# A change to a kernel

A Trainium2 kernel in Tile for eight cores. Each change is traced through the code before it is run; then its result is given, and at the end why.

## The inputs

From the reference program:

~~~python
kernel_name = 'mk_macaron_d1_jaxref_r8_800db0'
~~~

The reference program's inputs, by name, type and shape, before any split over the cores:

~~~text
L0_attn_x: bfloat16 [1, 2048, 128]
L0_attn_Wq: bfloat16 [128, 128]
L0_attn_Wk: bfloat16 [128, 128]
L0_attn_Wv: bfloat16 [128, 128]
L0_attn_Wo: bfloat16 [128, 128]
L0_attn_gn_weight: bfloat16 [128]
L0_attn_gn_bias: bfloat16 [128]
L0_ffn_Wqkv: bfloat16 [6, 128, 3072]
L0_ffn_q_scale: bfloat16 [6, 64]
L0_ffn_k_scale: bfloat16 [6, 64]
L0_ffn_Wo: bfloat16 [6, 1024, 128]
L0_ffn_ln_g: bfloat16 [6, 128]
L0_ffn_ln_b: bfloat16 [6, 128]
L0_ffn_W1: bfloat16 [6, 128, 682]
L0_ffn_b1: bfloat16 [6, 682]
L0_ffn_W2: bfloat16 [6, 341, 128]
L0_ffn_b2: bfloat16 [6, 128]
~~~

## The kernel

This version passes the check below.

~~~python
import math
from contextlib import ExitStack
import ml_dtypes
import numpy as np
import concourse.bass as bass
import concourse.tile as tile
from concourse import mybir
F32 = mybir.dt.float32
BF = mybir.dt.bfloat16
ALU = mybir.AluOpType
ACT = mybir.ActivationFunctionType
AX = mybir.AxisListType
DEP = 6
OWN = 256
TK = 288
TX = 289
LNEXP = "natural_log_exp_and_others"
NEG = -1.0e30
def input_shard_spec():
    return {}
def _consts():
    bf = ml_dtypes.bfloat16
    half = np.arange(0, 64, 2, dtype=np.float64)
    inv = 1.0 / 10000.0 ** (half / 64)
    t = np.arange(TK, dtype=np.float64)
    ph = t[None, :] * inv[:, None]
    base = (half + 0.4 * 64) / (1.4 * 64)
    power = (t - 144) / 16.0
    sc = base[:, None] ** power[None, :]
    tabs = np.stack([np.cos(ph) * sc, np.sin(ph) * sc, np.cos(ph) / sc, np.sin(ph) / sc], 0)
    tabs = np.tile(tabs, (1, 4, 1)).transpose(1, 0, 2)
    c = {"tabs": tabs.astype(bf)}
    p = np.arange(128)
    ident = np.eye(128)
    c["ident"] = ident.astype(bf)
    c["identf"] = ident.astype(np.float32)
    c["cm"] = (ident - 1.0 / 128).astype(np.float32)
    c["cmb"] = c["cm"].astype(bf)
    c["mean"] = np.full((128, 128), 1.0 / 128).astype(bf)
    d2 = np.zeros((128, 32))
    for cc in range(32):
        d2[64 * (cc % 2) : 64 * (cc % 2) + 64, cc] = 1
    c["d2"] = d2.astype(bf)
    e2 = np.zeros((128, 2, 128))
    for h in range(4):
        e2[32 * h, h % 2, 0:64] = 1
        e2[32 * h + 1, h % 2, 64:128] = 1
    c["e2"] = e2.astype(bf)
    oh = np.zeros((128, 2, 32))
    eb = np.zeros((128, 2, 2, 128))
    for k in range(2):
        for pp in range(128):
            oh[pp, k, 4 * k + pp // 32] = 1
            for g in range(4):
                eb[32 * g + 4 * k + pp // 32, k, g % 2, pp] = 1
    c["oh"] = oh.astype(bf)
    c["eb"] = eb.astype(bf)
    r = np.arange(32)[:, None]
    j = (np.arange(128) % 64)[None, :]
    mb = np.where((j >= r) & (j <= r + 32), 0.0, NEG)
    c["mb"] = np.tile(mb, (4, 1)).astype(bf)
    ohq = np.tile(np.eye(32), (4, 8))
    c["ohq"] = ohq.astype(bf)
    onesrow = np.zeros((8, 128, 2, 162))
    onesrow[:, ::32] = 1
    onesrow[0, :, 0, 0:33] = 0
    c["onesrow"] = onesrow.astype(bf)
    m0 = np.stack([np.tile(mb, (4, 1))] * 8)
    m0[0, :, 0:32] = NEG
    c["m0"] = m0.astype(bf)
    fl = np.ones((8, 128, 1))
    fl[0] = 0
    c["flag"] = fl.astype(np.float32)
    gam = 1.0 - np.exp(np.linspace(math.log(1 / 32.0), math.log(1 / 512.0), 8))
    hp = p // 16
    gp = gam[hp]
    s = np.arange(128)
    D = np.zeros((128, 2, 8, 128))
    for h in range(8):
        d0 = s[None, :] - s[:, None]
        D[:, 0, h] = np.where(d0 >= 0, gam[h] ** np.maximum(d0, 0), 0)
        D[:, 1, h] = gam[h] ** (d0 + 128)
    c["dec"] = D.astype(bf)
    c["qdec"] = (gp[:, None] ** (np.arange(256)[None, :] + 1)).astype(bf)
    c["kdec"] = np.stack([gam[None, hp] ** (255 - (s[:, None] + 128 * k)) for k in range(2)], 1).astype(bf)
    hm = np.zeros((128, 8))
    hm[p, hp] = 1
    c["hm"] = hm.astype(np.float32)
    c["b16"] = (hm @ hm.T / (2048.0 * 16.0)).astype(np.float32)
    c["hrow"] = np.broadcast_to(hm.T[None], (128, 8, 128)).astype(bf)
    rw = np.zeros((8, 128, 8))
    for rk in range(8):
        for r2 in range(rk):
            rw[rk, :, r2] = gp ** (256 * (rk - 1 - r2))
    c["rw"] = rw.astype(np.float32)
    return c
class K:
    def __init__(self, tc, ins, outs, es, pid, safe):
        self.tc, self.ins, self.outs, self.pid, self.safe = tc, ins, outs, pid, safe
        self.nc = tc.nc
        ep = es.enter_context
        self.cp = ep(tc.tile_pool(name="cp" + "s" * safe, bufs=1))
        self.wp = ep(tc.tile_pool(name="wp" + "s" * safe, bufs=1))
        self.wk = ep(tc.tile_pool(name="wk" + "s" * safe, bufs=1))
        self.w1 = ep(tc.tile_pool(name="w1" + "s" * safe, bufs=1))
        self.st = ep(tc.tile_pool(name="st" + "s" * safe, bufs=1))
        self.w2 = ep(tc.tile_pool(name="w2" + "s" * safe, bufs=2))
        self.pm = ep(tc.tile_pool(name="pm" + "s" * safe, bufs=2, space=bass.MemoryType.PSUM))
        self.psim = ep(tc.tile_pool(name="psim" + "s" * safe, bufs=1, space=bass.MemoryType.PSUM))
        self.pre = None
        self.gelus = []
    def px(self, s, shape, dt=F32):
        return self.pm.tile(shape, dt, name=f"px{s}", tag=f"px{s}")
    def sb(self, i, shape, dt=F32):
        return self.psim.tile(shape, dt, name=f"S{i}", tag=f"S{i}")
    def load_consts(self):
        nc, cp = self.nc, self.cp
        pid = self.pid
        C = _consts()
        self.c = {}
        ins = self.ins
        x = ins["L0_attn_x"]
        xr = x[0]
        self.xin = cp.tile([128, 3, 128], BF, name="xin")
        ho = ((pid + 7) % 8) * 256 + 223
        nc.sync.dma_start(out=self.xin[0:33, 0, :], in_=xr[bass.ds(ho, 33), :])
        for i in range(2):
            nc.sync.dma_start(out=self.xin[:, 1 + i, :], in_=xr[bass.ds(pid * 256 + 128 * i, 128), :])
        percore = ("m0", "flag", "rw", "onesrow")
        order = ["ident", "cm", "mean", "flag", "tabs", "oh", "eb", "mb", "ohq", "d2", "e2", "m0", "onesrow", "cmb"]
        if self.safe:
            order.append("identf")
        rest = [k for k in C if k not in order]
        def ld(k):
            a = C[k]
            dt = F32 if a.dtype == np.float32 else BF
            d = nc.inline_tensor(a, name=f"c{int(self.safe)}_{k}")
            if k in percore:
                t = cp.tile(list(a.shape[1:]), dt, name="k_" + k)
                nc.sync.dma_start(out=t[:], in_=d[bass.ds(pid, 1)].rearrange("o p ... -> (o p) ..."))
            else:
                t = cp.tile(list(a.shape), dt, name="k_" + k)
                nc.sync.dma_start(out=t[:], in_=d[:])
            self.c[k] = t
        for k in order:
            ld(k)
        rows = cp.tile([44, 128], BF, name="rows")
        q = nc.scalar
        q.dma_start(out=rows[0:6, :], in_=ins["L0_ffn_ln_g"][:, :])
        q.dma_start(out=rows[6:12, :], in_=ins["L0_ffn_ln_b"][:, :])
        q.dma_start(out=rows[12:18, :], in_=ins["L0_ffn_ln_b"][:, :])
        q.dma_start(out=rows[18:19, :], in_=ins["L0_attn_gn_weight"][:].rearrange("(o f) -> o f", o=1))
        q.dma_start(out=rows[19:20, :], in_=ins["L0_attn_gn_bias"][:].rearrange("(o f) -> o f", o=1))
        for r in range(4):
            q.dma_start(out=rows[20:26, 32 * r : 32 * r + 32], in_=ins["L0_ffn_q_scale"][:, 0:32])
            q.dma_start(out=rows[26:32, 32 * r : 32 * r + 32], in_=ins["L0_ffn_q_scale"][:, 32:64])
            q.dma_start(out=rows[32:38, 32 * r : 32 * r + 32], in_=ins["L0_ffn_k_scale"][:, 0:32])
            q.dma_start(out=rows[38:44, 32 * r : 32 * r + 32], in_=ins["L0_ffn_k_scale"][:, 32:64])
        b2r = cp.tile([65, 2, 128], BF, name="b2r")
        b1r = cp.tile([65, 2, 2, 342], BF, name="b1r")
        nc.gpsimd.memset(b1r[:], 0.0)
        for l in range(DEP):
            pp = 32 * (l % 3)
            q.dma_start(
                out=b1r[pp : pp + 1, l // 3, :, 0:341], in_=ins["L0_ffn_b1"][l : l + 1, :].rearrange("o (t c) -> o t c", t=2)
            )
            q.dma_start(out=b2r[pp : pp + 1, l // 3, :], in_=ins["L0_ffn_b2"][l : l + 1, :])
        self.rest = [(ld, k) for k in rest]
        self.rows, self.b1r, self.b2r = rows, b1r, b2r
        self.eps = cp.tile([128, 1], F32, name="eps")
        nc.vector.memset(self.eps[:], 1e-5)
        self.seen = cp.tile([128, 256], F32, name="seen")
        nc.gpsimd.memset(self.seen[:], 0.0)
        self.ones1 = cp.tile([128, 1], F32, name="ones1")
        nc.vector.memset(self.ones1[:], 1.0)
        self.lnb = cp.tile([128, 1], F32, name="lnb")
        nc.vector.memset(self.lnb[:], 10.0 * math.log(2.0))
    def small_params(self):
        nc, cp = self.nc, self.cp
        ps = self.px(0, [128, 64], BF)
        nc.tensor.transpose(ps[:, 0:44], self.rows[:], self.c["ident"][0:44, 0:44])
        self.col = cp.tile([128, 44], F32, name="col")
        nc.vector.tensor_copy(self.col[:], ps[:, 0:44])
        self.lnbb = cp.tile([128, 6], BF, name="lnbb")
        nc.vector.tensor_copy(self.lnbb[:], ps[:, 6:12])
    def load_w(self, l):
        nc, ins = self.nc, self.ins
        W = {}
        W["qk"] = self.wp.tile([128, 2048], BF, name=f"wqk{l}")
        raw = self.st.tile([128, 2048], BF, name="wqkr", tag="wqkr")
        nc.sync.dma_start(out=raw[:], in_=ins["L0_ffn_Wqkv"][l, :, 0:2048])
        src = raw[:].rearrange("p (a h t d) -> p t a h d", a=8, h=4, t=2)
        dst = W["qk"][:].rearrange("p (a t h d) -> p t a h d", a=8, t=2, h=4)
        for t in range(2):
            eng = nc.gpsimd if l else nc.vector
            eng.tensor_copy(dst[:, t], src[:, t])
        W["v"] = self.st.tile([128, 1024], BF, name="wv", tag="wv")
        nc.sync.dma_start(out=W["v"][:], in_=ins["L0_ffn_Wqkv"][l, :, 2048:3072])
        W["o"] = self.st.tile([128, 8, 128], BF, name="wo", tag="wo")
        nc.sync.dma_start(out=W["o"][:], in_=ins["L0_ffn_Wo"][l].rearrange("(c p) f -> p c f", p=128))
        W["w1"] = self.wp.tile([128, 2, 342], BF, name=f"w1{l}")
        nc.gpsimd.memset(W["w1"][:, :, 341:342], 0.0)
        nc.sync.dma_start(out=W["w1"][:, :, 0:341], in_=ins["L0_ffn_W1"][l].rearrange("p (t c) -> p t c", t=2))
        W["w2"] = self.wp.tile([114, 3, 128], BF, name=f"w2{l}")
        nc.gpsimd.memset(W["w2"][:, 2, :], 0.0)
        nc.sync.dma_start(out=W["w2"][:, 0:2, :], in_=ins["L0_ffn_W2"][l, 0:228, :].rearrange("(c p) f -> p c f", p=114))
        nc.sync.dma_start(out=W["w2"][0:113, 2, :], in_=ins["L0_ffn_W2"][l, 228:341, :])
        return W
    def tables(self, l, W):
        nc = self.nc
        tabs = self.c["tabs"]
        t8 = self.wp.tile([128, 2, 2, 2, TK], BF, name=f"t8{l}")
        for k in range(2):
            ca, sb_ = 20 + 12 * k + l, 26 + 12 * k + l
            for i, (tab, col, neg) in enumerate(((0, ca, 1.0), (1, sb_, -1.0), (0, sb_, 1.0), (1, ca, 1.0))):
                nc.gpsimd.tensor_scalar(
                    t8[:, k, i % 2, i // 2, :], tabs[:, 2 * k + tab, :], self.col[:, col : col + 1], neg, ALU.mult, ALU.mult
                )
        W["t8"] = t8
    def prep_a(self, l, W, late=None):
        nc = self.nc
        pt = self.px(1, [128, 1024], BF)
        for p in range(8):
            nc.tensor.transpose(pt[:, 128 * p : 128 * p + 128], W["v"][:, 128 * p : 128 * p + 128], self.c["ident"][:])
        wvt = self.w1.tile([128, 1024], BF, name="wvt", tag="wvt")
        e = [nc.scalar.activation(wvt[:], pt[:], ACT.Copy)]
        b0 = 32 * (l % 3)
        one = self.c["onesrow"][b0 : b0 + 1, 1, 0:1]
        for u in range(2):
            pl = self.px(u, [128, 342])
            o, br = pl[b0 : b0 + 1, :], self.b1r[b0 : b0 + 1, l // 3, u, :]
            nc.tensor.matmul(
                o, lhsT=self.lnbb[:, l : l + 1], rhs=W["w1"][:, u, :], start=True, stop=False, tile_position=(0, b0),
                skip_group_check=True,
            )
            nc.tensor.matmul(o, lhsT=one, rhs=br, start=False, stop=True, tile_position=(b0, b0), skip_group_check=True)
            e.append(nc.scalar.activation(br, o, ACT.Copy))
        if late is not None:
            for i in e:
                self.after(i, late)
        i = (nc.gpsimd if l else nc.vector).tensor_scalar(W["w1"][:], W["w1"][:], self.col[:, l : l + 1], None, ALU.mult)
        if l:
            self.after(i, self.came)
        W["vt"] = wvt
    def prep_b(self, l, W, late=None):
        nc = self.nc
        wvt = W["vt"]
        M = self.wp.tile([128, 16, 128], BF, name=f"M{l}")
        for half in range(2):
            for e in range(2):
                pmm = self.px(e, [128, 512])
                for i in range(4):
                    p = 4 * half + i
                    mm = nc.tensor.matmul(
                        pmm[:, 128 * i : 128 * i + 128],
                        lhsT=wvt[64 * e : 64 * e + 64, 128 * p : 128 * p + 128],
                        rhs=W["o"][64 * e : 64 * e + 64, p, :],
                        start=True, stop=True, tile_position=(64 * e, 0),
                    )
                    if late is not None:
                        self.after(mm, self.w2mm)
                dst = M[:].rearrange("p (a b) f -> p b a f", b=2)[:, e, 4 * half : 4 * half + 4, :]
                src = pmm[:].rearrange("p (a f) -> p a f", f=128)
                if e and late is None:
                    nc.vector.tensor_copy(dst, src)
                else:
                    i = nc.scalar.activation(dst, src, ACT.Copy)
                    if late is not None:
                        self.after(i, late)
        W["M"] = M
    def lnexp(self):
        if self.pre is not None and not self.gelus:
            return
        i = self.nc.scalar.preload_act_table_set(LNEXP)
        for g in self.gelus:
            self.after(i, g)
        self.pre, self.gelus = i, []
    def after(self, i, j):
        self.tc.add_manual_dep(
            i.ins, j.ins.name, mybir.DependencyInfo(mybir.DependencyClass.NoSync, mybir.DependencyReason.DATA), reason="order"
        )
    def sync(self, i, j):
        self.tc.add_manual_dep(
            i.ins, j.ins.name, mybir.DependencyInfo(mybir.DependencyClass.Sync, mybir.DependencyReason.DATA), reason="group"
        )
    def tact(self, *a, **k):
        i = self.nc.scalar.activation(*a, **k)
        if self.pre is not None:
            self.after(i, self.pre)
        return i
    def ln_rstd(self, s, xc, n, rstd):
        nc = self.nc
        sq = self.wk.tile([128, TX], BF, name="lnsq", tag=f"lnsq{s}")
        nc.scalar.activation(sq[:, 0:n], xc[:, 0:n], ACT.Square)
        var = self.px(s, [128, n])
        nc.tensor.matmul(var[:], lhsT=self.c["mean"][:], rhs=sq[:, 0:n], start=True, stop=True)
        self.tact(var[:], var[:], ACT.Ln, bias=self.eps[:])
        return self.tact(rstd[:, 0:n], var[:], ACT.Exp, scale=-0.5)
    def ln_full(self, s, x, dst):
        nc = self.nc
        n = x.shape[1]
        xc = self.px(s, [128, n])
        nc.tensor.matmul(xc[:], lhsT=self.c["cm"][:], rhs=x, start=True, stop=True)
        rstd = self.w1.tile([128, TX], F32, name="rstd", tag=f"rstd{s}")
        self.ln_rstd(s, xc, n, rstd)
        nc.vector.tensor_tensor(dst, xc[:], rstd[:, 0:n], ALU.mult)
    NK = (160, 128)
    K0 = (0, 160)
    XH = (34, 2)
    def attn(self, W):
        nc, c = self.nc, self.c
        X = self.X
        wq = W["qk"][:].rearrange("p (k g t m) -> p k g t m", k=2, g=4, t=2)
        t8 = W["t8"]
        xs = self.w2.tile([128, TK], BF, name="xs", tag="xs")
        KR = self.wk.tile([128, 2, 4, TK], BF, name="KR", tag="KR")
        d = [dict(), dict()]
        banks = {(0, 1): ("S0", "S1", "S2"), (1, 1): ("S3", "px1"), (1, 0): ("S0", "S1"), (0, 0): ("S2", "S3")}
        def shift(s):
            n, k0 = self.NK[s], self.K0[s]
            nc.vector.tensor_copy(xs[0:64, k0 : k0 + n], X[s][0:64, 2 : 2 + n])
            nc.vector.tensor_copy(xs[64:128, k0 : k0 + n], X[s][64:128, 1 : 1 + n])
        def keysT(s):
            px = self.px(s, [128, 2, 128], BF)
            for i in range(4):
                nc.tensor.transpose(
                    px[64 * (i % 2) : 64 * (i % 2) + 64, i // 2, :], xs[:, 128 * s + 32 * i : 128 * s + 32 * i + 64], c["ident"][:],
                    tile_position=(0, 64 * (i % 2)),
                )
            Xw = self.wk.tile([128, 2, 128], BF, name="Xw", tag=f"Xw{s}")
            nc.vector.tensor_copy(Xw[:], px[:])
            d[s]["Xw"] = Xw
        def span(s, k):
            return (self.K0[s], self.NK[s]) if k else (32 + 128 * s, 128)
        def proj(s, k):
            p0, n = span(s, k)
            qb = self.wk.tile([128, 8, n], BF, name="qb", tag=f"qb{s}{k}")
            sq = self.wk.tile([128, 8, n], BF, name="sq", tag=f"sq{s}{k}")
            if k:
                d[s]["ss"] = self.px(s, [128, self.NK[s]])
            per = 512 // n
            for b, tag in enumerate(banks[s, k]):
                cs = list(range(per * b, min(8, per * b + per)))
                ps = (self.pm if tag[0] == "p" else self.psim).tile([128, len(cs), n], F32, name=tag, tag=tag)
                for j, cc in enumerate(cs):
                    nc.tensor.matmul(ps[:, j, :], lhsT=wq[:, k, cc % 4, cc // 4], rhs=xs[:, p0 : p0 + n], start=True, stop=True)
                nc.scalar.activation(qb[:, cs[0] : cs[-1] + 1, :], ps[:], ACT.Copy)
            d[s]["qb", k], d[s]["sq", k] = qb, sq
        def squares(s, k):
            p0, n = span(s, k)
            qb, sq, ss = d[s]["qb", k], d[s]["sq", k], d[s]["ss"]
            for t in range(2):
                sl = slice(4 * t, 4 * t + 4)
                if k:
                    nc.scalar.activation(sq[:, sl, :], qb[:, sl, :], ACT.Square)
                else:
                    (nc.vector if s else nc.gpsimd).tensor_tensor(sq[:, sl, :], qb[:, sl, :], qb[:, sl, :], ALU.mult)
                for g in range(4):
                    o = self.NK[s] - n
                    mm = nc.tensor.matmul(
                        ss[32 * g : 32 * g + 32, o : o + n], lhsT=c["oh"][:, k, :], rhs=sq[:, 4 * t + g, :],
                        start=(k == 1 and t == 0), stop=(k == 0 and t == 1), tile_position=(0, 32 * g), skip_group_check=True,
                    )
                    if s == 0 and k == 0:
                        self.after(mm, d[1]["pb", 0])
        def rot(s, k):
            p0, n = span(s, k)
            qb = d[s]["qb", k][:].rearrange("p (t g) n -> p t g n", t=2)
            if k:
                ma = KR[:, :, :, p0 : p0 + n]
            else:
                QR = self.wk.tile([128, 2, 4, 128], BF, name="QR", tag=f"QR{s}")
                d[s]["QR"] = QR
                ma = QR[:]
            mb = self.w1.tile([128, 2, 4, n], BF, name="mb", tag=f"mb{s}{k}")
            shp = [128, 2, 4, n]
            nc.vector.tensor_tensor(ma, qb, t8[:, k, 0, :, p0 : p0 + n].unsqueeze(2).to_broadcast(shp), ALU.mult)
            nc.vector.tensor_tensor(mb[:], qb[:, ::-1], t8[:, k, 1, :, p0 : p0 + n].unsqueeze(2).to_broadcast(shp), ALU.mult)
            e0 = nc.vector if s == 0 and k == 0 else nc.gpsimd
            e1 = nc.gpsimd if s == 0 and k == 1 else nc.vector
            for t, eng in ((0, e0), (1, e1)):
                eng.tensor_tensor(ma[:, t], ma[:, t], mb[:, t], ALU.add)
            d[s]["ma", k] = ma
        def rnorm(s, ks):
            n = self.NK[s]
            sc = self.w2.tile([128, n], F32, name="ssc", tag=f"ssc{s}")
            nc.vector.tensor_scalar(sc[:], d[s]["ss"][:], 1e-24, None, ALU.max)
            self.tact(sc[:], sc[:], ACT.Ln, scale=float(2.0**20))
            rT = self.w2.tile([128, n], BF, name="rT", tag=f"rT{s}")
            self.tact(rT[:], sc[:], ACT.Exp, scale=-0.5, bias=self.lnb[:])
            for k in ks:
                d[s]["rT", k] = rT
        def norm(s, k):
            p0, n = span(s, k)
            o = self.NK[s] - n
            rT, ma = d[s]["rT", k], d[s]["ma", k]
            bcs = self.wk.tile([128, 4, n], BF, name="bcs", tag=f"bcs{s}{k}")
            pb = [self.px(s, [128, 2, n]) for _ in range(2)]
            for j in range(2):
                for b in range(2):
                    r = slice(64 * b, 64 * b + 64)
                    d[s]["pb", k] = nc.tensor.matmul(
                        pb[b][:, j, :], lhsT=c["eb"][r, k, j, :], rhs=rT[r, o : o + n], start=True, stop=True,
                        tile_position=(64 * b, 0),
                    )
            for b in range(2):
                nc.scalar.activation(bcs[:, 2 * b : 2 * b + 2, :], pb[b][:], ACT.Copy)
            nc.vector.tensor_tensor(ma, ma, bcs[:].unsqueeze(1).to_broadcast([128, 2, 4, n]), ALU.mult)
        def sim(s):
            S = [self.sb(h, [128, 256]) for h in range(4)]
            for wi in range(2):
                for h in range(4):
                    r = slice(32 * h, 32 * h + 32)
                    i = nc.tensor.matmul(
                        S[h][:, 128 * wi : 128 * wi + 128], lhsT=c["m0" if s == 0 and wi == 0 else "mb"][r, :], rhs=c["ohq"][r, 0:128],
                        start=(wi == 0), stop=False, tile_position=(32 * h, 0), skip_group_check=True,
                    )
                    if "exp" in d[1 - s]:
                        self.sync(i, d[1 - s]["exp"])
            d[s]["S"] = S
        def sim2(s, wi, behind=None):
            QR, S = d[s]["QR"], d[s]["S"]
            for wi in (wi,):
                for g in range(4):
                    for t in range(2):
                        for par in range(2):
                            i = 2 * wi + par
                            for h in range(4):
                                r = slice(32 * h, 32 * h + 32)
                                o = 128 * wi + 32 * g
                                kk = 128 * s + 32 * i
                                mm = nc.tensor.matmul(
                                    S[h][64 * par : 64 * par + 64, o : o + 32],
                                    lhsT=KR[r, t, g, kk : kk + 64], rhs=QR[r, t, g, 32 * i : 32 * i + 32],
                                    start=False, stop=(t == 1), tile_position=(32 * h, 64 * par), skip_group_check=True,
                                )
                                if behind is not None:
                                    self.after(mm, behind)
                                    behind = None
            return mm
        def soft(s):
            S = d[s]["S"]
            P = self.wk.tile([128, 4, 256], BF, name="P", tag=f"P{s}")
            den = self.px(s, [128, 256])
            for h in range(4):
                e = self.tact(P[:, h, :], self.less_max(s, S[h]) if self.safe else S[h][:], ACT.Exp, scale=8.0)
            d[s]["exp"] = e
            for h in range(4):
                i = nc.tensor.matmul(
                    den[32 * h : 32 * h + 32, :], lhsT=c["d2"][:], rhs=P[:, h, :], start=True, stop=True, tile_position=(0, 32 * h)
                )
                self.sync(i, e)
            d[s]["den"] = i
            ld = self.wk.tile([128, 256], F32, name="ld", tag=f"ld{s}")
            self.tact(ld[:], den[:], ACT.Ln)
            rd = self.wk.tile([128, 256], BF, name="rd", tag=f"rd{s}")
            d[s]["rdi"] = self.tact(rd[:], ld[:], ACT.Exp, scale=-1.0)
            nc.gpsimd.tensor_tensor(ld[:], ld[:], ld[:], ALU.mult)
            nc.gpsimd.tensor_tensor(self.seen[:], self.seen[:], ld[:], ALU.add)
            d[s].update(P=P, rd=rd)
        def spread(s, behind=None):
            rd = d[s]["rd"]
            pd = [self.px(s, [128, 2, 256]) for _ in range(2)]
            for i in range(2):
                for h2 in range(2):
                    r = slice(64 * h2, 64 * h2 + 64)
                    mm = nc.tensor.matmul(
                        pd[h2][:, i, :], lhsT=c["e2"][r, i, :], rhs=rd[r, :], start=True, stop=True, tile_position=(64 * h2, 0)
                    )
                    if behind is not None:
                        self.after(mm, behind)
                        behind = None
            d[s].update(pd=pd, spread=mm)
            return mm
        def pnorm(s):
            P, pd = d[s]["P"], d[s]["pd"]
            for h2 in range(2):
                nc.vector.tensor_tensor(P[:, 2 * h2 : 2 * h2 + 2, :], P[:, 2 * h2 : 2 * h2 + 2, :], pd[h2][:], ALU.mult)
        def pv(s):
            P, Xw = d[s]["P"], d[s]["Xw"]
            U = self.wk.tile([128, 4, 4, 4, 32], BF, name="U", tag=f"U{s}")
            for wi in range(2):
                for par in range(2):
                    r = slice(64 * par, 64 * par + 64)
                    pu = self.sb(2 * wi + par, [128, 4, 128])
                    mm = nc.tensor.matmul(
                        pu[:], lhsT=Xw[r, wi, :], rhs=P[r, :, 128 * wi : 128 * wi + 128], start=True, stop=True,
                        tile_position=(64 * par, 0),
                    )
                    if s:
                        self.after(mm, d[0]["den"])
                    dst = U[:, 2 * wi + par].rearrange("p h g q -> p h (g q)")
                    if par:
                        nc.vector.tensor_copy(dst, pu[:])
                    else:
                        self.uevac = nc.scalar.activation(dst, pu[:], ACT.Copy)
                        if s and wi:
                            self.after(self.uevac, d[0]["rdi"])
            d[s]["U"] = U
        def mout(s):
            U = d[s]["U"]
            po = self.px(s, [128, 4, 32])
            for g in range(4):
                for h in range(4):
                    mm = nc.tensor.matmul(
                        po[:], lhsT=W["M"][:, 4 * g + h, :], rhs=U[:, :, h, g, :],
                        start=(h == 0 and g == 0), stop=(h == 3 and g == 3),
                    )
                    if s:
                        self.after(mm, d[0]["spread"])
            own = X[s][:, self.XH[s] : self.XH[s] + 128]
            nc.vector.tensor_tensor(own, po[:].rearrange("p a b -> p (a b)"), own, ALU.add)
        shift(0)
        proj(0, 1)
        shift(1)
        proj(1, 1)
        squares(0, 1)
        rot(0, 1)
        proj(1, 0)
        rnorm(0, (1,))
        squares(1, 1)
        rot(1, 1)
        squares(1, 0)
        rnorm(1, (0, 1))
        norm(0, 1)
        proj(0, 0)
        rot(1, 0)
        norm(1, 1)
        norm(1, 0)
        keysT(1)
        squares(0, 0)
        sim(1)
        sim2(1, 0)
        sim2(1, 1)
        rnorm(0, (0,))
        rot(0, 0)
        norm(0, 0)
        keysT(0)
        soft(1)
        sim(0)
        sim2(0, 1, spread(1, sim2(0, 0)))
        pnorm(1)
        soft(0)
        pv(1)
        spread(0)
        pnorm(0)
        pv(0)
        mout(1)
        self.recv()
        mout(0)
        nc.vector.tensor_copy(X[1][:, 0:2], X[0][:, 160:162])
    def recv(self):
        nc = self.nc
        hg = self.w2.tile([128, 8, 34], F32, name="hg", tag="hg")
        self.gather(hg, self.X[1][:, 96:130])
        src = hg[:, bass.ds((self.pid + 7) % 8, 1), :].rearrange("p o f -> p (o f)")
        self.came = nc.gpsimd.tensor_scalar(self.X[0][:, 0:34], src, self.c["flag"][:], None, ALU.mult)
    def ffn(self, W, l):
        nc, c, X = self.nc, self.c, self.X
        d = [None] * 4
        last = []
        def head(s):
            n = self.XH[s] + 127
            xs = self.w2.tile([128, n], BF, name="xs2", tag=f"xs2{s}")
            i0 = nc.vector.tensor_copy(xs[0:64, :], X[s][0:64, 1 : 1 + n])
            i1 = nc.vector.tensor_copy(xs[64:128, :], X[s][64:128, 0:n])
            if last:
                self.after(i0, last[0])
            last[:] = [i1]
            xc = self.px(s, [128, n])
            nc.tensor.matmul(xc[:], lhsT=c["cmb"][:], rhs=xs[:], start=True, stop=True)
            rstd = self.w1.tile([128, TX], F32, name="rstd", tag=f"rstd{s}")
            d[s + 2] = self.ln_rstd(s, xc, n, rstd)
            xn = self.wk.tile([128, n], BF, name="xn", tag=f"xn{s}")
            nc.vector.tensor_tensor(xn[:], xc[:], rstd[:, 0:n], ALU.mult)
            d[s] = xn
        def tail(s):
            n = self.XH[s] + 127
            xn = d[s]
            b0 = 32 * (l % 3)
            hh = self.wk.tile([114, 3, n], BF, name="hh", tag=f"hh{s}")
            pp = [None, None]
            for u in (1, 0):
                pp[u] = self.sb(2 * s + u, [114, 3, n])
                for i in range(3):
                    nc.tensor.matmul(
                        pp[u][:, i, :], lhsT=self.b1r[b0 : b0 + 1, l // 3, u, 114 * i : 114 * i + 114],
                        rhs=c["onesrow"][b0 : b0 + 1, s, 0:n], start=(i == 0), stop=False, tile_position=(b0, 0), skip_group_check=True,
                    )
            for u in (1, 0):
                for i in range(3):
                    nc.tensor.matmul(
                        pp[u][:, i, :], lhsT=W["w1"][:, u, 114 * i : 114 * i + 114], rhs=xn[:], start=False, stop=(i == 2),
                        skip_group_check=True,
                    )
            po = self.px(s, [128, n])
            nc.tensor.matmul(
                po[:], lhsT=self.b2r[b0 : b0 + 1, l // 3, :], rhs=c["onesrow"][b0 : b0 + 1, s, 0:n], start=True, stop=False,
                tile_position=(b0, 0), skip_group_check=True,
            )
            ge = self.wk.tile([114, 3, n], BF, name="ge", tag=f"ge{s}")
            gi = nc.scalar.activation(ge[:], pp[1][:], ACT.Gelu)
            for i in d[2:]:
                self.after(gi, i)
            self.gelus.append(gi)
            nc.vector.tensor_tensor(hh[:], pp[0][:], ge[:], ALU.mult)
            for i in range(3):
                self.w2mm = nc.tensor.matmul(po[:], lhsT=W["w2"][:, i, :], rhs=hh[:, i, :], start=False, stop=(i == 2), skip_group_check=True)
            xx = X[s][:, 1 : 1 + n]
            nc.vector.tensor_tensor(xx, po[:], xx, ALU.add)
        head(0)
        head(1)
        tail(0)
        tail(1)
    def retention(self, z, x1):
        nc, c, cp = self.nc, self.c, self.cp
        wt = self.wt
        qT = cp.tile([128, 256], BF, name="r_qT")
        kT = cp.tile([128, 256], BF, name="r_kT")
        pq = self.px(0, [128, 512])
        nc.tensor.matmul(pq[:, 0:256], lhsT=wt[:, 0, :], rhs=z[:], start=True, stop=True)
        nc.tensor.matmul(pq[:, 256:512], lhsT=wt[:, 1, :], rhs=z[:], start=True, stop=True)
        nc.scalar.activation(qT[:], pq[:, 0:256], ACT.Copy)
        nc.vector.tensor_copy(kT[:], pq[:, 256:512])
        kn = cp.tile([128, 2, 128], BF, name="r_kn")
        vn = cp.tile([128, 2, 128], BF, name="r_vn")
        for s in range(2):
            pk = self.px(1, [128, 256])
            nc.tensor.matmul(pk[:], lhsT=z[:, 128 * s : 128 * s + 128], rhs=wt[:, 1:3, :], start=True, stop=True)
            nc.vector.tensor_tensor(kn[:, s, :], pk[:, 0:128], c["kdec"][:, s, :], ALU.mult)
            nc.scalar.activation(vn[:, s, :], pk[:, 128:256], ACT.Copy)
        pS = self.px(0, [128, 128])
        for s in range(2):
            nc.tensor.matmul(pS[:], lhsT=kn[:, s, :], rhs=vn[:, s, :], start=(s == 0), stop=(s == 1))
        hmb = c["hm"][:].unsqueeze(2).to_broadcast([128, 8, 16])
        Sm = cp.tile([128, 8, 16], F32, name="r_Sm")
        nc.vector.tensor_tensor(Sm[:], pS[:].rearrange("p (h e) -> p h e", e=16), hmb, ALU.mult)
        Sl = cp.tile([128, 16], F32, name="r_Sl")
        nc.vector.tensor_reduce(Sl[:], Sm[:].rearrange("p h e -> p e h"), AX.X, ALU.add)
        Sg = cp.tile([128, 8, 16], F32, name="r_Sg")
        self.gather(Sg, Sl[:])
        vm = self.wk.tile([128, 2, 8, 128], BF, name="r_vm", tag="U0")
        for s in range(2):
            nc.vector.tensor_tensor(vm[:, s], c["hrow"][:], vn[:, s, :].unsqueeze(1).to_broadcast([128, 8, 128]), ALU.mult)
        qm = self.wk.tile([128, 8, 256], BF, name="r_qm", tag="U1")
        for h in range(8):
            nc.vector.tensor_scalar(qm[:, h, :], qT[:], c["hm"][:, h : h + 1], None, ALU.mult)
        py = self.psim.tile([128, 256], F32, name="py", tag="S0")
        A = [self.wk.tile([128, 8, 128], BF, name=f"r_A{i}", tag=("qb00", "qb10", "qb11")[i]) for i in range(3)]
        combos = [(0, 0, 0), (0, 1, 1), (1, 1, 0)]
        for i, (s, t, d) in enumerate(combos):
            for hh in range(2):
                pa = self.px(hh, [128, 512])
                nc.tensor.matmul(
                    pa[:], lhsT=kT[:, 128 * s : 128 * s + 128], rhs=qm[:, 4 * hh : 4 * hh + 4, 128 * t : 128 * t + 128],
                    start=True, stop=True,
                )
                nc.vector.tensor_tensor(
                    A[i][:, 4 * hh : 4 * hh + 4, :], pa[:].rearrange("p (h t) -> p h t", t=128),
                    c["dec"][:, d, 4 * hh : 4 * hh + 4, :], ALU.mult,
                )
        Sw = cp.tile([128, 8, 16], F32, name="r_Sw")
        nc.vector.tensor_tensor(Sw[:], Sg[:], c["rw"][:].unsqueeze(2).to_broadcast([128, 8, 16]), ALU.mult)
        Si = cp.tile([128, 16], F32, name="r_Si")
        nc.vector.tensor_reduce(Si[:], Sw[:].rearrange("p r e -> p e r"), AX.X, ALU.add)
        Sb = cp.tile([128, 8, 16], BF, name="r_Sb")
        nc.vector.tensor_tensor(Sb[:], hmb, Si[:].unsqueeze(1).to_broadcast([128, 8, 16]), ALU.mult)
        qd = cp.tile([128, 256], BF, name="r_qd")
        nc.vector.tensor_tensor(qd[:], qT[:], c["qdec"][:], ALU.mult)
        nc.tensor.matmul(py[:], lhsT=Sb[:].rearrange("p h e -> p (h e)"), rhs=qd[:], start=True, stop=False, skip_group_check=True)
        for i, (s, t, d) in enumerate(combos):
            for h in range(8):
                nc.tensor.matmul(
                    py[:, 128 * t : 128 * t + 128], lhsT=vm[:, s, h, :], rhs=A[i][:, h, :], start=False,
                    stop=(i == 2 and h == 7), skip_group_check=True,
                )
        y = cp.tile([128, 256], F32, name="r_y")
        ys = cp.tile([128, 256], F32, name="r_ys")
        st = cp.tile([128, 2], F32, name="r_st")
        nc.scalar.activation(y[:], py[:], ACT.Copy, accum_out=st[:, 0:1])
        nc.scalar.activation(ys[:], py[:], ACT.Square, accum_out=st[:, 1:2])
        sg = cp.tile([128, 8, 2], F32, name="r_sg")
        self.gather(sg, st[:])
        s2 = cp.tile([128, 2], F32, name="r_s2")
        nc.vector.tensor_reduce(s2[:], sg[:].rearrange("p r e -> p e r"), AX.X, ALU.add)
        pz = self.px(0, [128, 2])
        nc.tensor.matmul(pz[:], lhsT=c["b16"][:], rhs=s2[:], start=True, stop=True)
        mv = cp.tile([128, 8], F32, name="r_mv")
        nc.vector.tensor_copy(mv[:, 0:2], pz[:])
        nc.vector.tensor_tensor(mv[:, 2:3], mv[:, 0:1], mv[:, 0:1], ALU.mult)
        nc.vector.tensor_tensor(mv[:, 3:4], mv[:, 1:2], mv[:, 2:3], ALU.subtract)
        self.tact(mv[:, 4:5], mv[:, 3:4], ACT.Ln, bias=self.eps[:])
        self.tact(mv[:, 5:6], mv[:, 4:5], ACT.Exp, scale=-0.5)
        nc.vector.tensor_tensor(mv[:, 6:7], mv[:, 5:6], self.col[:, 18:19], ALU.mult)
        nc.vector.tensor_tensor(mv[:, 7:8], mv[:, 0:1], mv[:, 6:7], ALU.mult)
        nb = cp.tile([128, 1], F32, name="r_nb")
        nc.vector.tensor_tensor(nb[:], self.col[:, 19:20], mv[:, 7:8], ALU.subtract)
        yn = cp.tile([128, 256], BF, name="r_yn")
        nc.vector.tensor_scalar(yn[:], y[:], mv[:, 6:7], nb[:], ALU.mult, ALU.add)
        pr = self.px(1, [128, 256])
        nc.tensor.matmul(pr[:], lhsT=wt[:, 3, :], rhs=yn[:], start=True, stop=True)
        nc.vector.tensor_tensor(x1[:, 33:TX], pr[:], x1[:, 33:TX], ALU.add)
    def gather(self, dst, src):
        with self.tc.collective(replica_groups=[list(range(8))], shared_outs=[dst[:]], sems=1) as cc:
            (recv,) = cc.sems
            cc.remote_dma_broadcast_einops(dst[:], src, remote_sem=recv, repeat="R p f -> S p R f")
            cc.wait_inc(recv, 16, acquire=[dst[:]])
    def stack(self, Ws, first):
        for l in range(DEP):
            if first and l + 1 < DEP:
                Ws.append(self.load_w(l + 1))
            self.lnexp()
            if first and l == 0:
                self.tables(0, Ws[0])
            self.attn(Ws[l])
            if first and l + 1 < DEP:
                self.tables(l + 1, Ws[l + 1])
            if first and l == 1:
                self.late_loads()
            if first and l + 1 < DEP:
                self.prep_a(l + 1, Ws[l + 1], self.uevac)
            self.ffn(Ws[l], l)
            if first and l + 1 < DEP:
                self.lnexp()
                self.prep_b(l + 1, Ws[l + 1], self.pre)
    def split(self, x):
        nc = self.nc
        nc.vector.tensor_copy(self.X[0][:, 1:162], x[:, 0:161])
        nc.vector.tensor_copy(self.X[1][:, 1:130], x[:, 160:TX])
    def halo(self, x):
        nc = self.nc
        hg = self.w2.tile([128, 8, 33], F32, name="hg33", tag="hg")
        snd = self.w2.tile([128, 33], F32, name="snd33", tag="snd")
        nc.vector.tensor_copy(snd[:], x[:, TX - 33 : TX])
        self.gather(hg, snd[:])
        src = hg[:, bass.ds((self.pid + 7) % 8, 1), :].rearrange("p o f -> p (o f)")
        nc.vector.tensor_scalar(x[:, 0:33], src, self.c["flag"][:], None, ALU.mult)
    def less_max(self, s, S):
        nc = self.nc
        idf = self.c["identf"]
        a = self.wk.tile([128, 256], F32, name="sfa", tag="sfa")
        nc.vector.tensor_copy(a[:], S[:])
        for wi in range(2):
            cs = slice(128 * wi, 128 * wi + 128)
            pt = self.px(s, [128, 128])
            nc.tensor.transpose(pt[:], a[:, cs], idf[:])
            m = self.wk.tile([128, 2], F32, name="sfm", tag="sfm")
            nc.vector.tensor_reduce(m[:], pt[:].rearrange("c (w k) -> c w k", w=2), AX.X, ALU.max)
            mw = self.wk.tile([128, 2, 64], F32, name="sfw", tag="sfw")
            nc.vector.tensor_copy(mw[:], m[:].unsqueeze(2).to_broadcast([128, 2, 64]))
            pm = self.px(s, [128, 128])
            nc.tensor.transpose(pm[:], mw[:].rearrange("c w k -> c (w k)"), idf[:])
            nc.vector.tensor_tensor(a[:, cs], a[:, cs], pm[:], ALU.subtract)
        return a[:]
    def late_loads(self):
        nc, cp = self.nc, self.cp
        for f, k in self.rest:
            f(k)
        wr = cp.tile([128, 4, 128], BF, name="wr")
        for i, k in enumerate("qkvo"):
            nc.sync.dma_start(out=wr[:, i, :], in_=self.ins["L0_attn_W" + k][:, :])
        pw = self.px(0, [128, 4, 128], BF)
        for i in range(4):
            nc.tensor.transpose(pw[:, i, :], wr[:, i, :], self.c["ident"][:])
        self.wt = cp.tile([128, 4, 128], BF, name="wt")
        nc.vector.tensor_copy(self.wt[:], pw[:])
    def merge(self, x0):
        nc = self.nc
        for i in range(2):
            o = x0[:, 33 + 128 * i : 161 + 128 * i]
            nc.vector.scalar_tensor_tensor(o, self.X[i][:, self.XH[i] : self.XH[i] + 128], 0.5, o, ALU.mult, ALU.add)
    def run(self, flag):
        nc, cp = self.nc, self.cp
        self.load_consts()
        c = self.c
        Ws = [self.load_w(0)]
        self.small_params()
        x0 = cp.tile([128, TX], F32, name="x0")
        x = cp.tile([128, TX], F32, name="x")
        self.X = [cp.tile([128, 34 + 128], F32, name="xA"), cp.tile([128, 2 + 128], F32, name="xB")]
        for t in self.X:
            nc.gpsimd.memset(t[:], 0.0)
        px = self.px(0, [128, 512], BF)
        nc.tensor.transpose(px[:, 0:33], self.xin[0:33, 0, :], c["ident"][0:33, 0:33])
        for i in range(2):
            nc.tensor.transpose(px[:, 64 + 128 * i : 192 + 128 * i], self.xin[:, 1 + i, :], c["ident"][:])
        nc.vector.tensor_copy(x0[:, 0:33], px[:, 0:33])
        nc.vector.tensor_copy(x0[:, 33:TX], px[:, 64:320])
        self.lnexp()
        self.ln_full(0, x0[:], x[:])
        nc.vector.tensor_scalar(x[:, 0:33], x[:, 0:33], c["flag"][:], None, ALU.mult)
        self.split(x)
        self.prep_a(0, Ws[0])
        self.prep_b(0, Ws[0])
        self.stack(Ws, True)
        self.merge(x0)
        self.lnexp()
        z = cp.tile([128, 256], BF, name="z")
        self.ln_full(1, x0[:, 33:TX], z[:])
        self.retention(z, x0)
        self.halo(x0)
        self.ln_full(0, x0[:], x[:])
        self.split(x)
        self.stack(Ws, False)
        self.merge(x0)
        pf = self.px(0, [128, 2, 128])
        for i in range(2):
            nc.tensor.transpose(pf[:, i, :], x0[:, 33 + 128 * i : 161 + 128 * i], c["identf"][:])
        yo = cp.tile([128, 257], BF, name="yo")
        top = cp.tile([128, 1], F32, name="top")
        nc.vector.tensor_scalar(self.seen[:], self.seen[:], 1600.0, None, ALU.is_le)
        nc.vector.tensor_reduce(top[:], self.seen[:], AX.X, ALU.min)
        nc.vector.tensor_scalar(yo[:, 256:257], top[:], -1.0, 1.0, ALU.mult, ALU.add)
        nc.vector.tensor_copy(yo[:, 0:256], pf[:].rearrange("p a b -> p (a b)"))
        yg = cp.tile([128, 8, 257], BF, name="yg")
        self.gather(yg, yo[:])
        out = self.outs[0][0].rearrange("(r i p) f -> i p r f", r=8, i=2)
        for i, q in enumerate((nc.sync, nc.scalar)):
            q.dma_start(out=out[i], in_=yg[:, :, 128 * i : 128 * i + 128])
        if self.safe:
            return
        bad = cp.tile([128, 1], F32, name="bad")
        nc.vector.tensor_reduce(bad[:], yg[:, :, 256:257].rearrange("p r o -> p (r o)"), AX.X, ALU.add)
        pb = self.px(0, [1, 1])
        nc.tensor.matmul(pb[:], lhsT=bad[:], rhs=self.ones1[:], start=True, stop=True)
        nc.vector.tensor_scalar(flag[:], pb[:], 0.0, None, ALU.is_gt)
def kernel(tc, ins, outs):
    nc = tc.nc
    pid = nc.partition_id()
    with ExitStack() as keep:
        pool = keep.enter_context(tc.tile_pool(name="keep", bufs=1))
        flag = pool.tile([1, 1], mybir.dt.int32, name="flag")
        with ExitStack() as es:
            K(tc, ins, outs, es, pid, False).run(flag)
        again = nc.values_load(flag[0:1, 0:1], min_val=0, max_val=1)
        with tc.If(again > 0):
            with ExitStack() as es:
                K(tc, ins, outs, es, pid, True).run(None)
~~~

## The check

Each version is built for the chip and then run in the instruction-level simulator with its race detector on. The run must end, and the outputs must be finite and agree with the reference within bounds. A version can fail by a data race, a semaphore race, a deadlock, NaN or inf, wrong values, a read of memory that it has not written, or a refusal by the build. The simulator fills memory that was never written with NaN and refuses most reads of bytes that still belong to an earlier tile. Tile gives a tile its slot at its first write; tiles of one tag take their slots in the order in which the code first writes them, while other ready work may be reordered; a deadlock over slots is found when the kernel is built.

## Change 1, to the kernel above

~~~diff
--- before.py
+++ after.py
@@ -107,7 +107,7 @@
         self.w2 = ep(tc.tile_pool(name="w2" + "s" * safe, bufs=2))
         self.pm = ep(tc.tile_pool(name="pm" + "s" * safe, bufs=2, space=bass.MemoryType.PSUM))
         self.psim = ep(tc.tile_pool(name="psim" + "s" * safe, bufs=1, space=bass.MemoryType.PSUM))
-        self.pre = None
+        self.pre = self.add1 = None
         self.gelus = []
     def px(self, s, shape, dt=F32):
         return self.pm.tile(shape, dt, name=f"px{s}", tag=f"px{s}")
@@ -319,7 +319,9 @@
         def shift(s):
             n, k0 = self.NK[s], self.K0[s]
             nc.vector.tensor_copy(xs[0:64, k0 : k0 + n], X[s][0:64, 2 : 2 + n])
-            nc.vector.tensor_copy(xs[64:128, k0 : k0 + n], X[s][64:128, 1 : 1 + n])
+            i = nc.vector.tensor_copy(xs[64:128, k0 : k0 + n], X[s][64:128, 1 : 1 + n])
+            if s == 0 and self.add1 is not None:
+                self.after(self.add1, i)
         def keysT(s):
             px = self.px(s, [128, 2, 128], BF)
             for i in range(4):
@@ -328,7 +330,7 @@
                     tile_position=(0, 64 * (i % 2)),
                 )
             Xw = self.wk.tile([128, 2, 128], BF, name="Xw", tag=f"Xw{s}")
-            nc.vector.tensor_copy(Xw[:], px[:])
+            d[s]["Xwi"] = nc.vector.tensor_copy(Xw[:], px[:])
             d[s]["Xw"] = Xw
         def span(s, k):
             return (self.K0[s], self.NK[s]) if k else (32 + 128 * s, 128)
@@ -344,7 +346,10 @@
                 ps = (self.pm if tag[0] == "p" else self.psim).tile([128, len(cs), n], F32, name=tag, tag=tag)
                 for j, cc in enumerate(cs):
                     nc.tensor.matmul(ps[:, j, :], lhsT=wq[:, k, cc % 4, cc // 4], rhs=xs[:, p0 : p0 + n], start=True, stop=True)
-                nc.scalar.activation(qb[:, cs[0] : cs[-1] + 1, :], ps[:], ACT.Copy)
+                if (s, k, b) == (0, 1, 1):
+                    nc.vector.tensor_copy(qb[:, cs[0] : cs[-1] + 1, :], ps[:])
+                else:
+                    nc.scalar.activation(qb[:, cs[0] : cs[-1] + 1, :], ps[:], ACT.Copy)
             d[s]["qb", k], d[s]["sq", k] = qb, sq
         def squares(s, k):
             p0, n = span(s, k)
@@ -354,7 +359,7 @@
                 if k:
                     nc.scalar.activation(sq[:, sl, :], qb[:, sl, :], ACT.Square)
                 else:
-                    (nc.vector if s else nc.gpsimd).tensor_tensor(sq[:, sl, :], qb[:, sl, :], qb[:, sl, :], ALU.mult)
+                    (nc.vector if s or t else nc.gpsimd).tensor_tensor(sq[:, sl, :], qb[:, sl, :], qb[:, sl, :], ALU.mult)
                 for g in range(4):
                     o = self.NK[s] - n
                     mm = nc.tensor.matmul(
@@ -384,7 +389,10 @@
         def rnorm(s, ks):
             n = self.NK[s]
             sc = self.w2.tile([128, n], F32, name="ssc", tag=f"ssc{s}")
-            nc.vector.tensor_scalar(sc[:], d[s]["ss"][:], 1e-24, None, ALU.max)
+            i = nc.vector.tensor_scalar(sc[:], d[s]["ss"][:], 1e-24, None, ALU.max)
+            if (s, ks) == (0, (0,)):
+                self.after(d[1]["nq"], i)
+                self.after(d[1]["Xwi"], i)
             self.tact(sc[:], sc[:], ACT.Ln, scale=float(2.0**20))
             rT = self.w2.tile([128, n], BF, name="rT", tag=f"rT{s}")
             self.tact(rT[:], sc[:], ACT.Exp, scale=-0.5, bias=self.lnb[:])
@@ -405,7 +413,7 @@
                     )
             for b in range(2):
                 nc.scalar.activation(bcs[:, 2 * b : 2 * b + 2, :], pb[b][:], ACT.Copy)
-            nc.vector.tensor_tensor(ma, ma, bcs[:].unsqueeze(1).to_broadcast([128, 2, 4, n]), ALU.mult)
+            d[s]["nq"] = nc.vector.tensor_tensor(ma, ma, bcs[:].unsqueeze(1).to_broadcast([128, 2, 4, n]), ALU.mult)
         def sim(s):
             S = [self.sb(h, [128, 256]) for h in range(4)]
             for wi in range(2):
@@ -483,7 +491,7 @@
                 for par in range(2):
                     r = slice(64 * par, 64 * par + 64)
                     pu = self.sb(2 * wi + par, [128, 4, 128])
-                    mm = nc.tensor.matmul(
+                    d[s]["pv"] = mm = nc.tensor.matmul(
                         pu[:], lhsT=Xw[r, wi, :], rhs=P[r, :, 128 * wi : 128 * wi + 128], start=True, stop=True,
                         tile_position=(64 * par, 0),
                     )
@@ -494,7 +502,7 @@
                         nc.vector.tensor_copy(dst, pu[:])
                     else:
                         self.uevac = nc.scalar.activation(dst, pu[:], ACT.Copy)
-                        if s and wi:
+                        if s:
                             self.after(self.uevac, d[0]["rdi"])
             d[s]["U"] = U
         def mout(s):
@@ -507,7 +515,7 @@
                         start=(h == 0 and g == 0), stop=(h == 3 and g == 3),
                     )
                     if s:
-                        self.after(mm, d[0]["spread"])
+                        self.after(mm, d[0]["spread"] if g < 2 else d[0]["pv"])
             own = X[s][:, self.XH[s] : self.XH[s] + 128]
             nc.vector.tensor_tensor(own, po[:].rearrange("p a b -> p (a b)"), own, ALU.add)
         shift(0)
@@ -538,7 +546,8 @@
         keysT(0)
         soft(1)
         sim(0)
-        sim2(0, 1, spread(1, sim2(0, 0)))
+        sim2(0, 0)
+        spread(1, sim2(0, 1))
         pnorm(1)
         soft(0)
         pv(1)
@@ -607,7 +616,7 @@
             for i in range(3):
                 self.w2mm = nc.tensor.matmul(po[:], lhsT=W["w2"][:, i, :], rhs=hh[:, i, :], start=False, stop=(i == 2), skip_group_check=True)
             xx = X[s][:, 1 : 1 + n]
-            nc.vector.tensor_tensor(xx, po[:], xx, ALU.add)
+            self.add1 = nc.vector.tensor_tensor(xx, po[:], xx, ALU.add)
         head(0)
         head(1)
         tail(0)
@@ -706,6 +715,7 @@
             cc.remote_dma_broadcast_einops(dst[:], src, remote_sem=recv, repeat="R p f -> S p R f")
             cc.wait_inc(recv, 16, acquire=[dst[:]])
     def stack(self, Ws, first):
+        self.add1 = None
         for l in range(DEP):
             if first and l + 1 < DEP:
                 Ws.append(self.load_w(l + 1))
~~~

### Trace

1. Hunks in diff order:
 - `self.pre = self.add1 = None`: one new attribute.
 - `shift(0)`: its second copy becomes `i`; `self.after(self.add1, i)` touches X[0], `xs` and the previous layer's add.
 - `keysT`: records `Xwi`.
 - `proj`: the copy for (0, 1, b=1) moves to VectorE; bank S1 into `qb01`.
 - `squares(0,0)`: t=1 moves from GpSimd to VectorE; tags `qb00`, `sq00`.
 - `rnorm(0,(0,))`: two edges place `d[1]["nq"]` and `d[1]["Xwi"]` behind the `sc` write.
 - `norm`: records `nq`.
 - `pv`: records `pv`; both `uevac` copies of s=1 now follow `d[0]["rdi"]`.
 - `mout(1)`: matmuls of g≥2 follow `d[0]["pv"]`.
 - `spread(1)` moves behind `sim2(0,1)`.
 - `ffn` records `add1`; `stack` resets it.

2. The `add1` edge. Its direction is unusual: `after(self.add1, i)` makes an instruction traced earlier wait for one traced later. Could `i` need `add1`? `tail(0)` sets `add1`, then `tail(1)` overwrites it, so layer l leaves the add into X[1]. In layer l+1, `i` reads `X[0][64:128, 1:161]`, written by `tail(0)` and, earlier, by `recv` and `mout(0)`. X[0] and X[1] are separate tiles. The only other input of `i` is a slot of `xs`, bufs=2: layer 2 reuses layer 0's slot, freed once layer 0's `keysT` and `proj` are done. No path leads back to `add1`.

3. Does the delayed `add1` hold a slot that `i` needs? It holds `po`, tag px1. `prep_b(l+1)` comes between and writes px1 tiles, but `i` uses no PSUM, and the tables, DMAs and `lnexp` preload are not its inputs. `shift(1)` reads X[1] and follows `add1` by data. First trip: l=0 has `add1` None, so no edge. Middle trip l=3: layer 2's add. Last trip l=5: layer 4's add; layer 5's add gets no edge. The reset in `stack` prevents an edge across the retention gathers. Within one stack no gather lies between `tail(1)` and the next `shift(0)`, since `recv` comes later in `attn`. Closed.

4. The edges in `rnorm(0,(0,))`. At that call `d[1]["nq"]` is from `norm(1,0)`, which overwrote that of `norm(1,1)`. Question: does `sc` need `nq`? `sc` reads `ss(0)`, finished by `squares(0,0)`, whose matmuls follow `d[1]["pb",0]`. That is a matmul reading `rT` of s=1 and `eb`; it precedes the ACT copy to `bcs`, which precedes `nq`. So the chain is pb → squares matmul → `sc` → `nq`, with pb → `bcs` → `nq` beside it. No arrow runs from `nq` to pb.

5. Slots along that chain. `qb00` comes from banks S2 and S3, taken by `proj(0,0)` before `sim(1)` in tag order, so `sim(1)`, whose `sim2` needs `nq`, is not ahead of it. `ss(0)` keeps one px0 slot through `norm(0,1)`, whose two `pb` tiles share the other. The write order there is pb[0], pb[1], pb[0]; pb[0]'s second matmul is ready work and may go ahead while pb[1] waits, and its ACT copy then frees the slot. That is unchanged by the diff and has no `nq` in it. `sc` itself is tag ssc0, bufs=2, with its earlier users finished. `sq00` has bufs=1 and is the previous layer's.

6. `Xwi` behind `sc`: `keysT(1)` holds a px1 slot longer. The next px1 tile is `den(1)`, or `less_max` tiles in the safe run, all after `sim2(1)` and hence after `nq`. `sc` needs no px1 tile later than `norm(1,0)`'s, and those are released by ACT copies, not by `nq`. No circle.

7. `proj(0,1)`, b=1: per = 512//160 = 3, so cs = [3,4,5], 3·160·4 = 1920 bytes in one bank. A VectorE copy with PSUM source and bf16 SBUF destination is legal: the Trainium skill lets VectorE read PSUM, and the 4-byte rule concerns writes into PSUM. Readers of `qb01` on ACT, VectorE and its own S1 successor in `proj(1,0)` get Tile's semaphores.

8. `squares(0,0)`, t=1 on VectorE: both inputs are the same SBUF slice, hence the same quadrant, so the hang described in the Trainium skill for two inputs starting in different quadrants does not arise. Elements 0–3 are written by GpSimd and 4–7 by VectorE, disjoint. Accumulation flags of `ss` are untouched.

9. `pv` and `uevac`. For s=1 the wi=0 ACT copy now also waits for `rdi(0)`. `rdi(0)` comes from `den(0)` through Ln and Exp; `den(0)` reads P0 and its bank is px0. The pu(1) matmuls were already behind `den(0)`. Nothing of `rdi(0)` reads U1 or S0, so no cycle.

10. `mout(1)`, g=0,1 after `spread(0)`; g=2,3 after `pv(0)`. `pv(0)` waits for `pnorm(0)`, `spread(0)` (two px0 slots, free after `den(0)`'s Ln), and banks S0–S3 freed by pv(1)'s evacuations. None needs `mout(1)`. The open group in px1 has its own bank; `pv(0)` starts only in S banks, so its `start=True` cannot clear the px1 bits. `d[0]["pv"]` exists, as `pv(0)` is called before `mout(1)`.

11. `spread(1, sim2(0,1))`: the returned `mm` is the last matmul; `spread(1)` needs two px1 slots and `rd(1)`. `sim2(0,*)` needs QR0, KR and S tiles initialised by `sim(0)`, which waits for `exp(1)`, not for `spread(1)`. S bits were cleared once at wi=0, and the halves use disjoint columns, so losing the interposed `spread` changes no sum.

12. Weighing: all new edges are order only; data dependencies remain traced. The riskiest are the edges against trace order, on `add1`, `nq` and `Xwi`; the first closes because `shift(0)` reads X[0] while `add1` writes X[1], the others because `sc` reaches back only to `pb`. The forecast is a pass, with leftover doubt over how the builder treats edges against trace order.

Verdict before the run: it passes the check (chance of passing: 86 in 100).

### Result

The version passed the check.

## Why change 1 passed

A near version deadlocked:

~~~text
concourse.bass_interp.DeadlockException: Deadlock detected!
Core 0, ins I-4711, InstTensorTensor from kernel.py::619 deadlocked waiting for instruction I-4874, InstTensorCopy from kernel.py::322 to start in instruction I-4711
Core 0, ins I-4713, InstTensorScalarPtr from kernel.py::780 deadlocked waiting for instruction I-4711, InstTensorTensor from kernel.py::619 to complete in instruction I-4713
Core 0, ins I-4717, InstMatmult from kernel.py::303 deadlocked waiting for instruction I-4713, InstTensorScalarPtr from kernel.py::780 to complete in instruction I-4717
[cut]
~~~

From that version to this one:

~~~diff
--- before.py
+++ after.py
@@ -716,4 +716,5 @@
             cc.wait_inc(recv, 16, acquire=[dst[:]])
     def stack(self, Ws, first):
+        self.add1 = None
         for l in range(DEP):
             if first and l + 1 < DEP:
~~~

The riskiest edge is `self.after(self.add1, i)`: it places an earlier-traced add behind a later-traced copy. Within one stack that is harmless, because `shift(0)` reads `X[0]` while the surviving `add1`, set by `tail(1)`, writes `X[1]`.

Between the two stacks the copy really does need that add. `merge` reads `X[1]` into `x0`; `ln_full`, `retention`, `halo`, a second `ln_full` and `split` lead from `x0` to the new `X[0]`, which the next `shift(0)` copies. `self.add1 = None` at the head of `stack` keeps the first stack's last add out of layer 0 of the second, so that edge is never recorded.

The near version lacks only that line. Its message shows part of the circle: I-4711, the `InstTensorTensor` that is the `tail(1)` add, waits for the copy I-4874 to start. I-4713, by its line the `scalar_tensor_tensor` of `merge`, here the one that reads `X[1]`, waits for I-4711, and the matmul I-4717, by its line the one in `ln_full`, waits for I-4713. The printed part does not show the way back to I-4874; the code supplies it. The deciding rule, that an added order edge must not oppose a data path, follows from the code and the message.

On a chip. No chip run of this version is shown, and a pass in the simulator leaves that open.

The trace in hindsight. The forecast was right. Step 3 decided it: "The reset in `stack` prevents an edge across the retention gathers", with no gather between `tail(1)` and the next `shift(0)` inside one stack. It did not spell out the path through `merge`, which the near run exposes.

One clause of step 9 is false: "Nothing of `rdi(0)` reads U1 or S0". `den(0)` reads P0, and the Exp in `soft(0)` makes P0 from S[0] to S[3], the first of which lies in bank S0. The conclusion of that step still holds, because this is the tile of `sim(0)`, which comes before the pu(1) tile in tag S0. Recounted: 512//160 = 3, cs = [3, 4, 5], 3·160·4 = 1920 bytes.

The doubt in step 12, how edges against trace order are treated, is settled for this build and simulator run: they are accepted where no data path opposes them. No step rested on left-out lines.

To carry over. When an order edge uses an instruction saved on the object across loop trips, check each place where the loop is entered again: the saved instruction may feed, through the code between the loops, the very one it is told to follow.
